# A change to a kernel

A Trainium2 kernel in raw Bass. Each change is traced through the code before it is run; then its result is given, and at the end why.

## The inputs

The reference program's inputs, by name, type and shape:

~~~text
x: float32 [8, 256, 256]
ctx_1024: float32 [8, 256, 256]
mask_Bx1xSxS2_if1: int32 [8, 1, 256, 256]
mask_BxSxS2_if1: int32 [8, 256, 256]
L0_xattn_wq: float32 [256, 256]
L0_xattn_bq: float32 [256]
L0_xattn_wk: float32 [256, 256]
L0_xattn_bk: float32 [256]
L0_xattn_wv: float32 [256, 256]
L0_xattn_bv: float32 [256]
L0_xattn_wo: float32 [256, 256]
L0_xattn_bo: float32 [256]
L0_ffn_W1: float32 [8, 256, 1024]
L0_ffn_b1: float32 [8, 1024]
L0_ffn_W2: float32 [8, 1024, 256]
L0_ffn_b2: float32 [8, 256]
L0_ffn_Wr: float32 [256, 8]
L0_ffn_br: float32 [8]
L1_ffn_w_gate: int32 [768, 256]
L1_ffn_w_up: int32 [768, 256]
L1_ffn_w_down: int32 [256, 768]
L2_xattn_Wq: float32 [256, 256]
L2_xattn_Wkv: float32 [512, 256]
L2_xattn_Wo: float32 [256, 256]
L2_ffn_Wg: float32 [256, 8]
L2_ffn_bg: float32 [8]
L2_ffn_W1: float32 [8, 256, 1024]
L2_ffn_b1: float32 [8, 1024]
L2_ffn_W2: float32 [8, 1024, 256]
L2_ffn_b2: float32 [8, 256]
L3_xattn_Wq: float32 [256, 256]
L3_xattn_bq: float32 [256]
L3_xattn_Wk: float32 [256, 256]
L3_xattn_bk: float32 [256]
L3_xattn_Wv: float32 [256, 256]
L3_xattn_bv: float32 [256]
L3_xattn_Wo: float32 [256, 256]
L3_xattn_bo: float32 [256]
L3_ffn_g_info: float32 [12, 2, 256]
L3_ffn_W_qkv: float32 [256, 768]
L3_ffn_W_proj: float32 [256, 256]
L3_ffn_b_proj: float32 [256]
~~~

## The kernel

This version passes the check below. Parts that the changes do not touch are left out, as marked.

~~~python
from contextlib import ExitStack
import numpy as np
import concourse.bass as bass
from concourse import mybir
F32 = mybir.dt.float32
BF16 = mybir.dt.bfloat16
I32 = mybir.dt.int32
U32 = mybir.dt.uint32
ALU = mybir.AluOpType
ACT = mybir.ActivationFunctionType
AX = mybir.AxisListType
P = 128
B, S, D = 8, 256, 256
# ... lines 14 to 21 left out
BIG = 1.0e30
# ... lines 23 to 28 left out
class Scope:
# ... lines 30 to 34 left out
    def __exit__(self, *what):
        self.blocks.__exit__(*what)
        if what[0] is None:
# ... lines 38 to 44 left out
        return self.ctx.__exit__(*what)
    def sb(self, name, shape, dt=F32):
        return self.ctx.enter_context(self.nc.sbuf_tensor(f"{self.name}_{name}", shape, dt))
# ... lines 48 to 57 left out
class RowStats:
# ... lines 59 to 80 left out
    def root(self, act, g):
# ... lines 82 to 86 left out
        nc.scalar.activation(self.std[:, a:z], self.mv[:, a:z, 1], ACT.Sqrt, bias=self.epst[:, 0:1]).then_inc(self.rooted, 1)
# ... lines 88 to 90 left out
def picked_attention(nc, name, x, ident, ones, rstd, mean, evens, scale, w, ctxT, mask):
    U, HALF = B * STEPS, PER_QT
    NY = U // HALF
    with Scope(nc, name) as s:
# ... lines 95 to 112 left out
        psT = [s.ps(f"psT{i}", [P, 2, 2, P]) for i in range(2)]
# ... lines 114 to 159 left out
        def _(pe):
# ... lines 161 to 187 left out
            def values_made(b):
# ... lines 189 to 191 left out
                for t in range(QT):
                    product(out[:, t, :], [kvT[:, b % 2, c, t * P:t * P + P] for c in range(DC)],
                            [W["wv"][:, c, :] for c in range(DC)], stop=False)
                    mm = nc.tensor.matmul(out[:, t, :], ones[0:1, :], Br["bv"][0:1, :], start=False, stop=True)
# ... lines 196 to 209 left out
            def transposes(u):
# ... lines 211 to 213 left out
                for kc in range(QT):
                    for e in range(2):
                        mm = nc.tensor.transpose(psT[u % 2][:, kc, e, :], prob[:, u % 4, e, kc * P:kc * P + P], ident[:])
# ... lines 217 to 243 left out
            def out_project(y):
                pe.wait_ge(oT_done, y + 1)
                product(psX[:, 1, :], [oT[:, c, :] for c in range(DC)], [W["wo"][:, c, :] for c in range(DC)], stop=False)
                nc.tensor.matmul(psX[:, 1, :], ones[0:1, :], Br["bo"][0:1, :], start=False, stop=False)
# ... lines 248 to 313 left out
        def _(act):
            def normalise(b):
# ... lines 316 to 318 left out
                for t in range(QT):
                    n = b * QT + t
                    last = nc.scalar.activation(xn[:, b % 2, t, :], x[:, n, :], ACT.Identity, bias=offset[:, n:n + 1], scale=rstd[:, n:n + 1])
                last.then_inc(x_norm, 1)
            def read_x(b):
# ... lines 324 to 326 left out
                nc.scalar.activation(xnT[:, b % 2, :, :], made[:], ACT.Copy).then_inc(xT_ev, 1)
            def read_q(b, e):
# ... lines 329 to 331 left out
                for c in range(DC):
                    last = nc.scalar.activation(q2[:, b % 2, e, c, :], made[:, c, :], ACT.Identity, bias=bq2[:, e, c:c + 1],
                                                scale=qscale[:, e:e + 1])
                last.then_inc(q_ev, 1)
            def read_k(b):
# ... lines 337 to 340 left out
                for c in range(DC):
                    last = nc.scalar.activation(kT[:, b % 2, c, :], src[:, c, :], ACT.Identity, bias=Bc["bk"][:, c:c + 1], scale=1.0)
                last.then_inc(k_ev, 1)
            def read_v(b):
# ... lines 345 to 350 left out
                for t in range(QT):
                    heads = vp[:, b % 2, t, :, :].rearrange("p c (h m) -> p c h m", m=P + DK)[:, :, :, 0:DK]
                    last = nc.scalar.activation(heads, src[:, t, :].rearrange("p (c h d) -> p c h d", c=DC, d=DK), ACT.Copy)
                last.then_inc(v_ev, 1)
            def copy_scores(u):
# ... lines 356 to 358 left out
                nc.scalar.activation(raw_sc[:, u % 2, :, :], sc[u % 2][:], ACT.Copy).then_inc(raw_set, 1)
            def exponents(u):
                act.wait_ge(max_done, u + 1)
                nc.scalar.activation(nmax[:, u % 2, :], top8[:, u % 2, :, 0], ACT.Copy, scale=-1.0).then_inc(nmax_set, 1)
# ... lines 363 to 365 left out
                for e in range(2):
                    last = nc.scalar.activation(expd[:, u % 2, e, :], sc_sb[:, u % 4, e, :], ACT.Exp, bias=nmax[:, u % 2, e:e + 1])
                last.then_inc(exp_done, 1)
            def exponents_left(u):
                p, qt, _, _ = place(u)
                act.wait_ge(marked, u + 1)
                for e in range(2):
                    last = nc.scalar.activation(rest[:, u % 2, e, :], left[:, u % 2, e, :], ACT.Exp, bias=nmax[:, u % 2, e:e + 1])
# ... lines 374 to 379 left out
                for e in range(2):
                    last = nc.scalar.activation(top_exp[:, e, :], top8[:, u % 2, e, :], ACT.Exp, bias=nmax[:, u % 2, e:e + 1],
                                                accum_out=rsum[:, y % 2, h + e:h + e + 1])
                last.then_inc(sum_done, 1)
            def copy_transposes(u):
# ... lines 385 to 387 left out
                nc.scalar.activation(probT[:, u % 2, :, :, :].rearrange("p k e q -> p (k e q)"),
                                     psT[u % 2][:].rearrange("p k e q -> p (k e q)"), ACT.Copy).then_inc(pT_done, 1)
            def widen_sums(y):
# ... lines 391 to 393 left out
                nc.scalar.activation(rinv[:], inv[:].unsqueeze(2).to_broadcast([P, H, DK]), ACT.Copy).then_inc(rinv_set, 1)
            def read_sums(y):
# ... lines 396 to 398 left out
                nc.scalar.activation(rT[:].rearrange("p c n -> p (c n)"), psX[:, 0, :], ACT.Copy).then_inc(rT_done, 1)
            def read_out(y):
                act.wait_ge(out_ps, y + 1)
                nc.scalar.activation(x[:, y, :], psX[:, 1, :], ACT.Copy).then_inc(x_done, 1)
# ... lines 403 to 442 left out
        def _(dve):
# ... lines 444 to 492 left out
            nc.vector.tensor_scalar(qscale[:], even[:, 0:2], scale, None, ALU.mult)
            for e in range(2):
                last = nc.vector.tensor_scalar(bq2[:, e, :], Bc["bq"][:], even[:, e:e + 1], scale, ALU.mult, ALU.mult)
# ... lines 496 to 511 left out
def paired_attention(nc, name, x, ident, rstd, mean, evens, scale, w, o_at, ctxT=None, rope=None, groups=None, kv_at=None, x_in=None, store=None):
    NQ, LATE = 4 * B, 5
    LAST = NQ + 11
    with Scope(nc, name) as s:
# ... lines 516 to 519 left out
        stats = RowStats(s, nc, x, rstd, nmean, negative=True) if groups is None else None
# ... lines 521 to 536 left out
        if rope is not None:
            cosT, sinT = s.sb("cosT", [P, S]), s.sb("sinT", [P, S])
            turned = s.sb("turned", [P, 2, DC, S])
        if groups is not None:
            groups, mrow = groups
# ... lines 542 to 553 left out
        bank = [s.ps(f"bank{g}", [P, 2, S]) for g in range(8)]
# ... lines 555 to 566 left out
        n_w = 1 + len(Br) + (4 if groups is not None else 0)
        given = ctxT is not None or kv_at is not None
        n_q = 2 + len(Bc) + (2 if rope is not None else 0)
        turns = [("xT", 0), ("q", 0), ("k", 0), ("v", 0), ("xT", 1)]
        for n in range(LAST):
# ... lines 572 to 575 left out
            if groups is not None:
                turns += [[("rv", b - 1)], [("rf", b - 1), ("rs", b)], [], [("rt", b)]][t]
        most = {"pv": 2 * B, "s1": 4 * NQ, "s2": 4 * NQ}
        turns = [(what, i) for what, i in turns if 0 <= i < most.get(what, B) and (kv_at is None or what not in ("k", "v"))]
        turn_of = {use: i for i, use in enumerate(turns)}
        reader = {"s1": max_done, "s2": exp_done, "xT": xT_ev, "q": q_ev, "k": k_ev, "v": v_ev, "nm": q2_set, "pv": o_ev, "out": x_done}
        if groups is not None:
            reader.update({"rs": rg_exp, "rt": rg_read, "rv": rg_cut, "rf": rg_half})
        def bank_of(what, i):
            return bank[turn_of[what, i] % 8]
        block = s.block()
        @block.sync
        def _(sp):
# ... lines 589 to 619 left out
            if rope is not None:
                sp.dma_start(cosT[:], rope[0]).then_inc(q_in, 16)
                sp.dma_start(sinT[:], rope[1]).then_inc(q_in, 16)
            if groups is not None:
                for e in range(2):
                    for f in range(4):
                        sp.dma_start(mrow[DK * (1 - e) + 1 + f % 2:P:32, f // 2, e, :], groups[f:f + 1, :].to_broadcast([4, TOK]))\
# ... lines 627 to 633 left out
            if groups is not None:
                sp.dma_start(mk[:], groups[2:4, :]).then_inc(m_in, 16)
# ... lines 636 to 641 left out
            if groups is not None:
# ... lines 643 to 662 left out
        @block.tensor
        def _(pe):
            def take(what, i):
                at = turn_of[what, i]
                if at >= 8:
                    pe.wait_ge(reader[turns[at - 8][0]], turns[at - 8][1] + 1)
                return bank[at % 8]
            def product(out, lhs, rhs):
                for c in range(DC):
                    mm = nc.tensor.matmul(out, lhs[c], rhs[c], start=(c == 0), stop=(c == DC - 1))
                return mm
            def busy(out, n):
                keep_busy(nc, out[:].rearrange("p e n -> p (e n)"), ident, n)
            def x_turned(b):
                out = take("xT", b)
                if b == 0 and groups is None:
                    busy(out, 2)
                pe.wait_ge(x_norm, b + 1)
                for c in range(DC):
                    for t in range(QT):
                        mm = nc.tensor.transpose(out[:, c, t * P:t * P + P], xn[:, b % 2, t, c * P:c * P + P], ident[:])
                mm.then_inc(xT_ps, 1)
            def projected(b, what):
                out = take(what, b)
                if b == 0 and what == "q" and groups is None:
                    busy(out, 2)
                if what == "q" or not given:
                    pe.wait_ge(xT_ev, b + 1)
                else:
                    pe.wait_ge(kv_in[b % 2], (b // 2 + 1) * 16)
                src = xnT if what == "q" else kvT
                for o in range(DC):
                    if what == "v":
                        mm = product(out[:, o, :], [kvT[:, b % 2, c, o * P:o * P + P] for c in range(DC)],
                                     [W["wv"][:, c, :] for c in range(DC)])
                    else:
                        mm = product(out[:, o, :], [W["w" + what][:, c, o * P:o * P + P] for c in range(DC)],
                                     [src[:, b % 2, c, :] for c in range(DC)])
                mm.then_inc({"k": k_ps, "q": q_ps, "v": v_ps}[what], 1)
            def scores_1(n):
                b, c, qt = n // 4, n % 4 // 2, n % 2
                out = [take("s1", 4 * n + j) for j in range(4)]
                if n == 0 and rope is not None:
                    busy(out[0], 4)
                if n % 4 == 0:
                    pe.wait_ge(qd_set, b + 1)
                    if kv_at is None:
                        pe.wait_ge(k2_set, b + 1)
                    else:
                        pe.wait_ge(kv_in[b % 3], 32 * (b // 3 + 1))
                for e in (1, 0):
                    for j in range(4):
                        r = slice(32 * j, 32 * j + 32)
                        mm = nc.tensor.matmul(out[j][:, 1 - e, :], qd[r, b % 2, e, c, qt * P:qt * P + P], k2[r, b % 3, e, c, :],
                                              start=True, stop=True)
                        if e == 0:
                            mm.then_inc(s1_done, 1)
            def scores_2(z):
                b, c, kc = z // 4, z % 4 // 2, z % 2
# ... lines 722 to 738 left out
            def values(y):
                b, c = y // 2, y % 2
                out = take("pv", y)
                if y == 2 * B - 1:
                    busy(out, 1)
# ... lines 744 to 753 left out
            def out_project(b):
                out = take("out", b)
                if b == B - 1:
                    busy(out, 8)
                if groups is None:
# ... lines 759 to 794 left out
            for what, there, n in (("q", q_in, n_q), ("k", k_in, 1), ("v", v_in, 1)):
                if kv_at is not None and what != "q":
                    continue
                pe.wait_ge(there, 16 * n)
                projected(0, what)
            x_turned(1)
            pe.wait_ge(w_in, 16 * n_w)
            if groups is not None:
                pe.wait_ge(m_in, 16 * 9)
            for n in range(LAST):
# ... lines 805 to 824 left out
                if groups is not None and t == 0 and 0 <= b - 1 < B:
                    register_values(b - 1)
                if groups is not None and t == 1 and 0 <= b - 1 < B:
                    register_fold(b - 1)
                if groups is not None and t == 1 and b < B:
                    register_scores(b)
                if groups is not None and t == 3 and b < B:
                    register_turns(b)
        @block.gpsimd
        def _(pool):
# ... lines 835 to 859 left out
            def q_parted(b):
                if rope is not None:
# ... lines 862 to 868 left out
                if groups is not None:
# ... lines 870 to 877 left out
            def k_parted(b):
# ... lines 879 to 884 left out
                if groups is not None:
# ... lines 886 to 923 left out
        def _(act):
            def read_x(b):
# ... lines 926 to 931 left out
                nc.scalar.activation(xnT[:, b % 2, :, :], bank_of("xT", b)[:], ACT.Copy).then_inc(xT_ev, 1)
            def read_q(b):
                act.wait_ge(q_ps, b + 1)
                if b >= 2:
                    act.wait_ge(qd_set, b - 1)
                    if groups is not None:
                        act.wait_ge(rg_set, b - 1)
                src = bank_of("q", b)
                if "bq" in Bc:
                    for c in range(DC):
                        last = nc.scalar.activation(qf[:, b % 2, c, :], src[:, c, :], ACT.Identity, bias=bqs[:, c:c + 1], scale=scale)
                else:
                    last = nc.scalar.activation(qf[:, b % 2, :, :], src[:], ACT.Copy, scale=scale)
                last.then_inc(q_ev, 1)
            def read_k(b):
                act.wait_ge(k_ps, b + 1)
                if b >= 2:
                    act.wait_ge(k2_set, b - 1)
                    if groups is not None:
                        act.wait_ge(rg_sc, b - 1)
                src = bank_of("k", b)
                if "bk" in Bc:
                    for c in range(DC):
                        last = nc.scalar.activation(kf[:, b % 2, c, :], src[:, c, :], ACT.Identity, bias=Bc["bk"][:, c:c + 1], scale=1.0)
                else:
                    last = nc.scalar.activation(kf[:, b % 2, :, :], src[:], ACT.Copy)
# ... lines 958 to 965 left out
            def read_values(y):
# ... lines 967 to 969 left out
                nc.scalar.activation(oraw[:, y % 2, :, :], bank_of("pv", y)[:], ACT.Copy).then_inc(o_ev, 1)
            def register_exp(b):
# ... lines 972 to 974 left out
                nc.scalar.activation(rg_e[:], bank_of("rs", b)[0:RG, 0, :], ACT.Exp, bias=rg_nmax[:, 0:1],
# ... lines 976 to 979 left out
            if "bq" in Bc:
                nc.scalar.activation(bqs[:], Bc["bq"][:], ACT.Copy, scale=scale).then_inc(bqs_set, 1)
# ... lines 982 to 989 left out
            for n in range(LAST):
# ... lines 991 to 1002 left out
                if groups is not None and t == 1 and b < B:
                    register_exp(b)
        @block.vector
        def _(dve):
            swap = [i ^ 1 for i in range(32)]
            def read_v(b):
                dve.wait_ge(v_ps, b + 1)
                if b >= 3:
                    dve.wait_ge(pv_ps, 2 * (b - 2))
                    if groups is not None:
# ... lines 1013 to 1118 left out
            if rope is not None:
# ... lines 1120 to 1124 left out
            for n in range(LAST):
                b, t = divmod(n, 4)
                if groups is not None and t == 0 and b < B:
# ... lines 1128 to 1132 left out
                if rope is not None and t == 1 and b + 1 < B:
# ... lines 1134 to 1140 left out
                if groups is not None and t == 0 and 0 <= b - 1 < B:
                    register_cut(b - 1)
                if groups is not None and t == 1 and 0 <= b - 1 < B:
                    register_half(b - 1)
                if groups is not None and t == 1 and b < B:
                    register_max(b)
                if groups is not None and t == 2 and b < B:
                    register_probs(b)
                if groups is not None and t == 3 and b < B:
                    register_read(b)
                if groups is not None and t == 1 and 0 <= (n - 13) // 4 < B:
# ... lines 1152 to 1167 left out
def moe(nc, dma, name, k_top, x, ident, rstd, mean, c, wr, br, table, rows_x, rows_y):
    NB, KT = moe_blocks(k_top), k_top * NT
    rows_y = rows_y[0:P + KT * P + NB * P, :]
    with Scope(nc, name) as s:
# ... lines 1172 to 1190 left out
        ones = s.sb("ones", [P, KT])
# ... lines 1192 to 1201 left out
        psT, psL, psR, psI = (psX, psY[0]), s.ps("psL", [P, 512]), psY[1], psH[0]
        sums, invs = psR[:, 0:2 * KT * E], psI[:].rearrange("p f n -> p (f n)")[:, 0:2 * NB]
        w_in, x_norm, t_done, t_read, l_done, step, hot_done, ranked, exp_in, exp_out = (
            s.sem(n) for n in ("w_in", "x_norm", "t_done", "t_read", "l_done", "step", "hot_done", "ranked", "exp_in", "exp_out"))
# ... lines 1206 to 1230 left out
        def _(pe):
# ... lines 1232 to 1260 left out
            for t in range(NT + 1):
                if t < NT:
# ... lines 1263 to 1265 left out
                    for c_ in range(DC):
                        mm = nc.tensor.transpose(psT[t % 2][:, c_ * P:c_ * P + P], xn[:, t, c_ * P:c_ * P + P], ident[:])
# ... lines 1268 to 1277 left out
            nc.tensor.matmul(sums[:, 0:KT * E], c["before"][:], hot_rows, start=True, stop=True)
            nc.tensor.matmul(sums[:, KT * E:], c["ones"][:], hot_rows, start=True, stop=True).then_inc(ranked, 1)
# ... lines 1280 to 1296 left out
        def _(act):
            def read_t(t):
# ... lines 1299 to 1301 left out
                nc.scalar.activation(xT[:, t % 2, :, :].rearrange("p c n -> p (c n)"), psT[t % 2][:, 0:D], ACT.Copy)\
                    .then_inc(t_read, 1)
            def gelu(j):
# ... lines 1305 to 1307 left out
                for f in range(FC):
                    if f % 4 == 0:
                        act.wait_ge(h_done, 2 * j + f // 4 + 1)
                    nc.scalar.activation(hT[:, p, f, :], psH[2 * p + f // 4][:, f % 4, :], ACT.Gelu,
                                         bias=wt1[:, p, ROW_B1 + f:ROW_B1 + f + 1]).then_inc(g_done, 1)
# ... lines 1313 to 1370 left out
        def _(dve):
            n_steps = [0]
            def then(ins):
                n_steps[0] += 1
                ins.then_inc(step, 1)
                dve.wait_ge(step, n_steps[0])
# ... lines 1377 to 1393 left out
            nc.vector.memset(ones[:], 1.0)
# ... lines 1395 to 1428 left out
            for e in range(E):
                ins = nc.vector.tensor_tensor_scan(incl[:, e, :], ones[:], tot[:, :, e], 0.0, ALU.mult, ALU.add)
# ... lines 1431 to 1434 left out
            then(nc.vector.tensor_tensor_scan(nb_end[:], ones[:, 0:E], nb[:], 0.0, ALU.mult, ALU.add))
# ... lines 1436 to 1480 left out
            for g in range(NT // 4):
                dve.wait_ge(back[g], 16 * k_top)
                for k in range(k_top):
                    for t in range(4 * g, 4 * g + 4):
                        if k:
                            dve.wait_ge(added, 4 * k_top * g + t - 4 * g + 1)
                        nc.vector.scalar_tensor_tensor(out=x[:, t, :], in0=yb[:, k * NT + t, :], scalar=gate[:, k, t:t + 1],
                                                       in1=x[:, t, :], op0=ALU.mult, op1=ALU.add).then_inc(added, 1)
    for p in range(2):
        for counted in (w1_in, w2_in, rows_out):
            counted[p].base += 16 * ((NB + 1 - p) // 2)
    for p in range(4):
        rows_in[p].base += 16 * ((NB + 3 - p) // 4)
KB = 16
WB = S // KB
LAG = 3
SLOTS = S + LAG * (KB - 1)
CH = 16
TOP = 512.0
def alignment(nc, x, ident, rstd, mean, consts, ctx, ctxT, dist, kv_w, k_at, kv_at):
    with Scope(nc, "dtw") as s:
        ctx_sb = s.sb("ctx", [P, NT, D])
        aa = s.sb("aa", [P, NT])
        nmean = s.sb("nmean", [P, NT])
        stats = RowStats(s, nc, x, rstd, nmean, negative=True)
        kv_sb = [s.sb(n, [P, DC, D]) for n in ("kw", "kw_pairs", "vw")]
        kx = s.sb("kx", [P, 2, 2, DC, S])
        vd = s.sb("vd", [P, 2, QT, H, 2 * DK])
        KV_ORDER = list(range(4, B)) + list(range(4))
        xn = s.sb("xn", [P, 2, QT, D])
        xm2, xsq = s.sb("xm2", [P, 2, DC, S]), s.sb("xsq", [P, 2, DC, S])
# ... lines 1512 to 1515 left out
        d = s.sb("d", [P, WB, SLOTS])
        near = s.sb("near", [P, 2, WB])
        r = s.sb("r", [P, 1 + WB, 2 + SLOTS])
        left, dg, uz = (s.sb(n, [P, CH, 1 + SLOTS]) for n in ("left", "dg", "uz"))
        down_at = s.sb("down_at", [P, SLOTS])
        via, v, dv = s.sb("via", [P, 2, SLOTS]), s.sb("v", [P, 2, 1 + SLOTS]), s.sb("dv", [P, SLOTS])
        pick_top, pick = s.sb("pick_top", [B, 2, S]), s.sb("pick", [P, 2, SLOTS])
        entry, mine = s.sb("entry", [B, CH]), s.sb("mine", [P, CH])
        u = s.sb("u", [P, CH + 1])
        spots = s.sb("spots", [P, 2, CH, CH])
        ends = s.sb("ends", [P, 2, QT, B])
        du, side, on = d, (xn, xsq), xm2
        psT = [s.ps(f"psT{i}", [P, 512]) for i in range(2)]
        psD = [s.ps(f"psD{i}", [P, QT, S]) for i in range(2)]
        psB = [s.ps(f"psB{i}", [P, 512]) for i in range(2)]
        psS = [s.ps(f"psS{i}", [P, 512]) for i in range(2)]
        psG, psU, psE, psA = [psT[0], psT[1], psS[0], psS[1]], psB[0], psB[1], psD
        ends_ps = psE[:, 0:2 * QT * B].rearrange("p (k q b) -> p k q b", k=2, q=QT)
        ctx_in, tab_in = s.sem("ctx_in"), s.sem("tab_in")
        a_in, dd_out = [s.sem(f"a_in{p}") for p in range(4)], [s.sem(f"dd_out{p}") for p in range(2)]
        d_first, d_second = [s.sem(f"d_first{k}") for k in range(KB)], s.sem("d_second")
        x_norm, t_done, m2_done, sq_done, b_ps, b_read, d_ps, d2_done, cut, dd_done, aa_done = (
            s.sem(n) for n in ("x_norm", "t_done", "m2_done", "sq_done", "b_ps", "b_read", "d_ps",
                               "d2_done", "cut", "dd_done", "aa_done"))
        corner, pad_set, near_set, step, moved, passed = (
            s.sem(n) for n in ("corner", "pad_set", "near_set", "step", "moved", "passed"))
        col_set = s.sem("col_set")
        chain, row_set, top_ps, walked, entry_ps, inner, spot_set = (
            s.sem(n) for n in ("chain", "row_set", "top_ps", "walked", "entry_ps", "inner", "spot_set"))
        e_done, e_read, sides_set, laid, spread, added = (
            s.sem(n) for n in ("e_done", "e_read", "sides_set", "laid", "spread", "added"))
        kv_w_in, kv_ps, kv_ev, vd_one = (s.sem(n) for n in ("kv_w_in", "kv_ps", "kv_ev", "vd_one"))
# ... lines 1548 to 1551 left out
        def _(sp):
# ... lines 1553 to 1562 left out
            sp.dma_start(down_at[:], consts["down_at"]).then_inc(tab_in, 16)
# ... lines 1564 to 1571 left out
            for k in range(KB):
                sp.dma_start(d[B * k:B * k + B, :, LAG * k:LAG * k + S // 2], dist[:, WB * k:WB * k + WB, 0:S // 2])\
                    .then_inc(d_first[k], 16)
            for k in range(KB):
                sp.dma_start(d[B * k:B * k + B, :, LAG * k + S // 2:LAG * k + S], dist[:, WB * k:WB * k + WB, S // 2:S])\
# ... lines 1577 to 1588 left out
        def _(pe):
            def turn(b):
# ... lines 1591 to 1594 left out
                for c in range(DC):
                    for t in range(QT):
                        mm = nc.tensor.transpose(psT[b % 2][:, c * S + t * P:c * S + t * P + P],
                                                 xn[:, b % 2, t, c * P:c * P + P], ident[:])
                mm.then_inc(t_done, 1)
            def distances(b):
# ... lines 1601 to 1607 left out
                                              start=(c == 0), stop=(c == DC - 1))
                mm.then_inc(d_ps, 1)
                pe.wait_ge(sq_done, b + 1)
                if b >= 2:
                    pe.wait_ge(b_read, b - 1)
                for c in range(DC):
                    mm = nc.tensor.matmul(psB[b % 2][:, 0:S], consts["ones"][:], xsq[:, b % 2, c, :], start=(c == 0),
                                          stop=(c == DC - 1))
                mm.then_inc(b_ps, 1)
            turn(0)
            for b in range(B):
                if b + 1 < B:
                    turn(b + 1)
                distances(b)
            for t in range(LAG, SLOTS):
                pe.wait_ge(step, t - LAG + 1)
                if t >= LAG + 2:
                    pe.wait_ge(passed, t - LAG - 1)
                nc.tensor.matmul(psS[t % 2][:, 0:1], consts["shift"][:], r[:, WB, 2 + t - LAG:3 + t - LAG],
                                 start=True, stop=True).then_inc(moved, 1)
            pe.wait_ge(passed, SLOTS - LAG)
            pe.wait_ge(kv_w_in, 48)
            pe.wait_ge(dd_done, B)
            for i, b in enumerate(KV_ORDER):
                if i >= 4:
                    pe.wait_ge(a_again[i - 4], 16)
                if i >= 2:
                    pe.wait_ge(kv_ev, 3 * (i - 1))
                for w in range(2):
                    for o in range(DC):
                        for c in range(DC):
                            mm = nc.tensor.matmul((psT[i % 2][:, o * S:o * S + S] if w else psD[i % 2][:, o, :]),
                                                  kv_sb[w][:, c, o * P:o * P + P], aT[:, b % 4, c, :],
                                                  start=(c == 0), stop=(c == DC - 1))
                    mm.then_inc(kv_ps, 1)
# ... lines 1643 to 1649 left out
            for n, c in enumerate(range(CH - 1, 0, -1)):
# ... lines 1651 to 1653 left out
                nc.tensor.matmul(psG[g % 4][0:B, n % 2 * S:n % 2 * S + S], consts["chunk_of"][:, c * B:c * B + B],
                                 dv[:, LAG * c:LAG * c + S], start=True, stop=True).then_inc(top_ps, 1)
            pe.wait_ge(walked, CH - 1)
            nc.tensor.matmul(psU[:, 0:CH], consts["batch_rows"][:], entry[:], start=True, stop=True).then_inc(entry_ps, 1)
            pe.wait_ge(spot_set, 2)
            for k in range(2):
                for q in range(QT):
                    mm = nc.tensor.matmul(ends_ps[:, k, q, :], spots[:, k, q * 8:q * 8 + 8, :].rearrange("p c r -> p (c r)"),
                                          consts["batch_of"][:], start=True, stop=True)
# ... lines 1663 to 1673 left out
        def _(pool):
            for b in range(B):
# ... lines 1676 to 1686 left out
                if b == 3:
                    nc.gpsimd.memset(r[:], BIG).then_inc(corner, 1)
# ... lines 1689 to 1693 left out
            nc.gpsimd.memset(entry[:, CH - 1:CH], TOP - S + 0.5).then_inc(col_set, 1)
            nc.gpsimd.memset(vd[:].rearrange("p i t h m -> p (i t h m)"), 1.0).then_inc(vd_one, 1)
        @block.scalar
        def _(act):
            def squares(b):
# ... lines 1699 to 1702 left out
                nc.scalar.activation(xsq[:, b % 2, :, :].rearrange("p c n -> p (c n)"), psT[b % 2][:], ACT.Square)\
                    .then_inc(sq_done, 1)
            def row_norms(b):
# ... lines 1706 to 1708 left out
                nc.scalar.activation(bb[:, b % 2, :], psB[b % 2][:, 0:S], ACT.Copy).then_inc(b_read, 1)
# ... lines 1710 to 1718 left out
                if b < B:
                    for t in range(QT):
                        n = b * QT + t
                        if n >= 2:
                            act.wait_ge(aa_done, n - 1)
                        nc.scalar.activation(junk[:, n % 2, :], ctx_sb[:, n, :], ACT.Square,
                                             accum_out=aa[:, n:n + 1]).then_inc(aa_done, 1)
                    row_norms(b)
                if b + 1 < B:
                    squares(b + 1)
                if b:
                    roots(b - 1)
            act.wait_ge(corner, 2)
            for t in range(LAG, SLOTS):
                act.wait_ge(moved, t - LAG + 1)
                nc.scalar.activation(r[:, 0, 2 + t:3 + t], psS[t % 2][:, 0:1], ACT.Identity,
                                     bias=consts["outside"][:, 0:1], scale=1.0).then_inc(passed, 1)
            for i in range(B):
                if i >= 2:
                    act.wait_ge(kv_out[i % 2], 32 * (i // 2))
                act.wait_ge(kv_ps, 3 * i + 1)
                nc.scalar.activation(kx[:, i % 2, 0, :, :], psD[i % 2][:], ACT.Copy).then_inc(kv_ev, 1)
                act.wait_ge(kv_ps, 3 * i + 2)
                nc.scalar.activation(kx[:, i % 2, 1, :, :].rearrange("p c n -> p (c n)"), psT[i % 2][:], ACT.Copy).then_inc(kv_ev, 1)
                act.wait_ge(kv_ps, 3 * i + 3)
                if i == 0:
                    act.wait_ge(vd_one, 1)
                for t in range(QT):
                    last = nc.scalar.activation(vd[:, i % 2, t, :, 0:DK],
                                                psB[i % 2][:, t * D:t * D + D].rearrange("p (h d) -> p h d", d=DK), ACT.Copy)
                last.then_inc(kv_ev, 1)
            act.wait_ge(e_read, 1)
            for b in range(B):
                if b >= 2:
                    act.wait_ge(laid, b - 1)
                for q in range(QT):
                    for k, sign in enumerate((-4.0, 4.0)):
                        ins = nc.scalar.activation(side[k][:, b % 2, q, :], consts["down"][:], ACT.Relu, bias=ends[:, k, q, b:b + 1],
                                                   scale=sign)
                ins.then_inc(sides_set, 1)
        @block.vector
        def _(dve):
            def minus_two(b):
# ... lines 1762 to 1764 left out
                nc.vector.tensor_scalar(xm2[:, b % 2, :, :].rearrange("p c n -> p (c n)"), psT[b % 2][:], -2.0, None,
# ... lines 1766 to 1777 left out
            stats.moments(dve, 0)
            stats.moments(dve, 1)
            minus_two(0)
            for b in range(B):
                if b + 1 < B:
                    minus_two(b + 1)
                squared(b)
            dve.wait_ge(corner, 2)
            for t in range(SLOTS):
                if t % LAG == 0 and t // LAG < KB:
                    dve.wait_ge(d_first[t // LAG], 16)
                if t == S // 2:
                    dve.wait_ge(d_second, 16 * KB)
                if t:
                    dve.wait_ge(step, t)
                nc.vector.tensor_tensor(near[:, t % 2, :], r[:, 1:1 + WB, 1 + t], r[:, 0:WB, 1 + t], ALU.min)\
                    .then_inc(near_set, 1)
                dve.wait_ge(near_set, t + 1)
                if t >= LAG:
                    dve.wait_ge(passed, t - LAG + 1)
                nc.vector.tensor_tensor_scan(r[:, 1:1 + WB, 2 + t], near[:, t % 2, :], d[:, :, t], r[:, 0, 2 + t:3 + t],
                                             ALU.min, ALU.add).then_inc(step, 1)
            done = [0]
            def then(ins):
                done[0] += 1
                ins.then_inc(chain, 1)
                dve.wait_ge(chain, done[0])
            def flat(t):
                return t.rearrange("p r j -> p (r j)")
            down = consts["down"]
            above, above_left, beside = r[:, 0:WB, 2:], r[:, 0:WB, 1:1 + SLOTS], r[:, 1:1 + WB, 1:1 + SLOTS]
            dve.wait_ge(step, SLOTS)
            dve.wait_ge(tab_in, 16)
            dve.wait_ge(col_set, 5)
            nc.vector.tensor_tensor(dg[:, :, 1:], above_left, above, ALU.is_le)
            then(nc.vector.tensor_tensor(left[:, :, 1:], above, above_left, ALU.min))
            nc.vector.tensor_tensor(left[:, :, 1:], left[:, :, 1:], beside, ALU.is_gt)
            then(nc.vector.scalar_tensor_tensor(out=uz[:, :, 1:], in0=dg[:, :, 1:], scalar=0.75,
                                                in1=down_at[:].unsqueeze(1).to_broadcast([P, CH, SLOTS]), op0=ALU.mult, op1=ALU.add))
            then(nc.vector.tensor_tensor_scan(flat(uz[:]), flat(left[:]), flat(uz[:]), 0.0, ALU.mult, ALU.max))
            then(nc.vector.tensor_copy(v[:, 0, 1:], uz[:, 0, 1:]))
            for n in range(1, CH):
                old = v[:, (n - 1) % 2, :]
                then(nc.vector.tensor_tensor(via[:, 0, :], old[:, 0:SLOTS], dg[:, n, 1:], ALU.mult))
                then(nc.vector.tensor_tensor(via[:, 1, :], via[:, 0, :], old[:, 1:], ALU.max))
                then(nc.vector.tensor_tensor_scan(v[:, n % 2, 1:], left[:, n, 1:], via[:, 1, :], 0.0, ALU.mult, ALU.max))
            exits = v[:, (CH - 1) % 2, :]
            nc.vector.tensor_tensor(dv[:], exits[:, 1:], exits[:, 0:SLOTS], ALU.subtract).then_inc(row_set, 1)
            then(nc.vector.tensor_tensor(du[:], uz[:, :, 1:], uz[:, :, 0:SLOTS], ALU.subtract))
            for n, c in enumerate(range(CH - 1, 0, -1)):
                dve.wait_ge(top_ps, min(n + 2 - n % 2, CH - 1))
# ... lines 1829 to 1834 left out
            nc.vector.scalar_tensor_tensor(out=mine[:], in0=psU[:, 0:CH], scalar=1.0, in1=consts["chunk_is"][:], op0=ALU.mult,
                                           op1=ALU.mult, accum_out=u[:, CH:CH + 1]).then_inc(inner, 1)
            for n in range(CH - 1, -1, -1):
                dve.wait_ge(inner, CH - n)
                nc.vector.scalar_tensor_tensor(out=pick[:, n % 2, :], in0=down_at[:], scalar=u[:, n + 1:n + 2], in1=du[:, n, :],
                                               op0=ALU.is_ge, op1=ALU.mult, accum_out=u[:, n:n + 1]).then_inc(inner, 1)
            dve.wait_ge(inner, CH + 1)
            for k in range(2):
                nc.vector.tensor_tensor(spots[:, k, :, :], u[:, k:k + CH].unsqueeze(1).to_broadcast([P, CH, CH]),
                                        consts["chunk_is"][:].unsqueeze(2).to_broadcast([P, CH, CH]), ALU.mult).then_inc(spot_set, 1)
# ... lines 1845 to 1863 left out
def gated_ffn(nc, name, x, ident, rstd, mean, w_gate, w_up, w_down, k_at, kv_at, rope, evens):
    with Scope(nc, name) as s:
# ... lines 1866 to 1875 left out
        psT, psY = s.ps("psT", [P, 512]), s.ps("psY", [P, QT, D])
# ... lines 1877 to 1886 left out
        def _(sp):
            for q, (n, src) in enumerate((("g", w_gate), ("u", w_up), ("d", w_down))):
                sp.dma_start(raw[n][:], src.rearrange("(c p) n -> p c n", p=P)).then_inc(w_in[q], 16)
            for t, a in ((cosT, rope[0]), (sinT, rope[1]), (even, evens)):
# ... lines 1891 to 1920 left out
        def _(pe):
            def up(b, p, again):
                pe.wait_ge(x_norm, b + 1)
                pe.wait_ge(t_read, b)
                for c in range(DC):
                    for t in range(QT):
                        mm = nc.tensor.transpose(psT[:, c * S + t * P:c * S + t * P + P], xn[:, p, t, c * P:c * P + P], ident[:])
# ... lines 1928 to 1969 left out
        def _(act):
# ... lines 1971 to 1979 left out
            nc.scalar.activation(W["u"][:].rearrange("p c n -> p (c n)"), raw["u"][:].rearrange("p c n -> p (c n)"), ACT.Copy, scale=QSCALE)\
# ... lines 1981 to 1988 left out
        def _(dve):
# ... lines 1990 to 1996 left out
            def transposed(b, p, again):
# ... lines 1998 to 2000 left out
                nc.vector.tensor_copy(xnT[:, p, :, :].rearrange("p c n -> p (c n)"), psT[:]).then_inc(t_read, 1)
# ... lines 2002 to 2044 left out
def find_groups(nc, name, x, ident, ones, rstd, mean, wq, qg, regs, flags, mrow):
    with Scope(nc, name) as s:
# ... lines 2047 to 2061 left out
        psT, psQ = [s.ps(f"psT{i}", [P, DC, S]) for i in range(2)], [s.ps(f"psQ{i}", [P, QT, D]) for i in range(2)]
        psF, psE, psA = s.ps("psF", [P, 512]), s.ps("psE", [P, 512]), s.ps("psA", [P, 512])
        (w_in, off_set, x_norm, t_done, t_read, q_ps, squared, n2_set, multiplied, dot_set, rooted, step, g_in, g_out, e_in, e_turned, e_set, e_out,
         c_done, f_done, r_done, z_set, stored) = (
            s.sem(n) for n in ("w_in", "off_set", "x_norm", "t_done", "t_read", "q_ps", "squared", "n2_set", "multiplied", "dot_set",
                               "rooted", "step", "g_in", "g_out", "e_in", "e_turned", "e_set", "e_out",
# ... lines 2068 to 2078 left out
        def _(pe):
            def turn(b):
# ... lines 2081 to 2083 left out
                for c in range(DC):
                    for t in range(QT):
                        mm = nc.tensor.transpose(psT[b % 2][:, c, t * P:t * P + P], xn[:, b % 2, t, c * P:c * P + P], ident[:])
# ... lines 2087 to 2109 left out
            nc.tensor.matmul(psA[:, 0:2], ones[0:2, :], end_by[:], start=True, stop=True).then_inc(e_out, 1)
# ... lines 2111 to 2113 left out
        def _(act):
            def normalise(b):
# ... lines 2116 to 2118 left out
                for t in range(QT):
                    n = b * QT + t
                    last = nc.scalar.activation(xn[:, b % 2, t, :], x[:, n, :], ACT.Identity, bias=offset[:, n:n + 1], scale=rstd[:, n:n + 1])
                last.then_inc(x_norm, 1)
            def read_t(b):
# ... lines 2124 to 2126 left out
                nc.scalar.activation(xT[:, b % 2, :, :], psT[b % 2][:], ACT.Copy).then_inc(t_read, 1)
# ... lines 2128 to 2136 left out
            def clear(f, e):
                nc.scalar.activation(mrow[:, f, e, :], zero[:], ACT.Copy)
# ... lines 2139 to 2163 left out
        def _(dve):
            n = [0]
            def then(ins):
                n[0] += 1
                ins.then_inc(step, 1)
                dve.wait_ge(step, n[0])
# ... lines 2170 to 2205 left out
            then(nc.vector.scalar_tensor_tensor(out=t1[:], in0=reg[:], scalar=-BIG, in1=sim[:], op0=ALU.mult, op1=ALU.add))
            then(nc.vector.tensor_reduce(ends[:, 0:1], t1[:], AX.X, ALU.max))
            then(nc.vector.scalar_tensor_tensor(out=t1[:], in0=reg[:], scalar=BIG, in1=sim[:], op0=ALU.mult, op1=ALU.add))
# ... lines 2209 to 2219 left out
            then(nc.vector.tensor_tensor(col[:, 0, :], t1[:], reg[:], ALU.max))
            nc.vector.tensor_tensor(t1[:], col[:, 0, :], reg[:], ALU.subtract).then_inc(step, 1)
            n[0] += 1
            then(nc.vector.tensor_scalar(col[:, 1, :], col[:, 0, :], -1.0, 1.0, ALU.mult, ALU.add))
            nc.vector.tensor_scalar(col[:, 2, :], col[:, 1, :], -BIG, None, ALU.mult)
            nc.vector.tensor_scalar(col[:, 3, :], t1[:], -BIG, None, ALU.mult).then_inc(c_done, 1)
            dve.wait_ge(f_done, 1)
            nc.vector.tensor_copy(rows[:], psF[0:4 * NT, 0:P]).then_inc(r_done, 1)
def program(nc, t, out):
    with Scope(nc, "all") as s:
        x = s.sb("x", [P, NT, D])
        ident = s.sb("ident", [P, P])
        rstd, mean = s.sb("rstd", [P, NT]), s.sb("mean", [P, NT])
        consts = {"before": s.sb("before", [P, P]), "ones": s.sb("ones", [P, P]), "iota": s.sb("iota", [P, S]),
                  "lane": s.sb("lane", [P, 1]), "down": s.sb("down", [P, S]), "shift": s.sb("shift", [P, P]),
                  "outside": s.sb("outside", [P, 1]), "chunk_of": s.sb("chunk_of", [P, P]), "chunk_is": s.sb("chunk_is", [P, CH]),
                  "batch_of": s.sb("batch_of", [P, B]), "batch_rows": s.sb("batch_rows", [B, P])}
        NB = moe_blocks(2)
        rows_x = nc.dram_tensor("rows_x", (TOK, D), F32, kind="Internal").ap()
        rows_y = nc.dram_tensor("rows_y", (P + 2 * TOK + NB * P, D), F32, kind="Internal").ap()
        dma = {n: [Counted(s.sem(f"{n}{p}")) for p in range(q)]
               for n, q in (("fetched_w1", 2), ("fetched_w2", 2), ("rows_in", 4), ("rows_out", 2))}
        first, rest = s.sem("first_rows"), s.sem("rest")
        tiles, all_in = RowStats.FIRST, 16 * (1 + len(consts))
        def load_rest(queue):
            queue.dma_start(x[:, tiles:, :], t["x"].rearrange("b (t p) d -> p (b t) d", p=P)[:, tiles:, :]).then_inc(rest, 16)
            for n, a in consts.items():
                queue.dma_start(a[:], t[f"c_{n}"]).then_inc(rest, 16)
        def load_first(queue):
            queue.dma_start(x[:, 0:tiles, :], t["x"].rearrange("b (t p) d -> p (b t) d", p=P)[:, 0:tiles, :]).then_inc(first, 16)
            queue.dma_start(ident[:], t["c_ident"]).then_inc(first, 16)
# ... lines 2251 to 2256 left out
        moe(nc, dma, "l0f", 1, x, ident, rstd, mean, consts, t["L0_wr"], t["L0_br"], (t["L0_table1"], t["L0_table2"]), rows_x, rows_y)
        dist = nc.dram_tensor("dist", (B, S, S), F32, kind="Internal").ap()
        k_at, kv_at = (nc.dram_tensor(n, (B, P, m * S), F32, kind="Internal").ap() for n, m in (("k_at", 4), ("kv_at", 8)))
        alignment(nc, x, ident, rstd, mean, {**consts, "down_at": t["c_down_at"]}, t["ctx"], t["ctxT"], dist,
                  (t["L2_wk"], t["L2_wk_pairs"], t["L2_wv"]), k_at, kv_at)
        gated_ffn(nc, "l1f", x, ident, rstd, mean, t["L1_gate"], t["L1_up"], t["L1_down"], k_at, kv_at, (t["c_cos"], t["c_sin"]), t["c_even"])
        paired_attention(nc, "l2a", x, ident, rstd, mean, t["c_even"], 1.0,
                         weights("L2_", {k: k for k in ("wq", "wo")}), o_at, rope=(t["c_cos"], t["c_sin"]), kv_at=kv_at)
        moe(nc, dma, "l2f", 2, x, ident, rstd, mean, consts, t["L2_wr"], t["L2_br"], (t["L2_table1"], t["L2_table2"]), rows_x, rows_y)
        picked_attention(nc, "l3a", x, ident, consts["ones"], rstd, mean, t["c_even"], DK ** -0.5,
                         weights("L3_", {k: k for k in ("wq", "wk", "wv", "wo", "bq", "bk", "bv", "bo")}), t["ctxT"], t["mask"])
        flags = nc.dram_tensor("flags", (4, TOK), F32, kind="Internal").ap()
        with Scope(nc, "groups") as sg:
            mrow = sg.sb("mrow", [P, 2, 2, TOK])
            find_groups(nc, "l3g", x, ident, consts["ones"], rstd, mean, t["L3f_wq"], t["L3f_guide"], t["c_reg"], flags, mrow)
            w = weights("L3f_", {k: k for k in ("wq", "wk", "wv", "wo", "bo")})
            w.update({k: t[f"c_rg_{k}"] for k in ("sel", "own", "fold", "one")})
            paired_attention(nc, "l3f", x, ident, rstd, mean, t["c_even"], DK ** -0.5, w, o_at, groups=(flags, mrow), store=out)
def kernel(**inputs):
    import concourse.bacc as bacc
    from concourse.bass_utils import run_bass_kernel_spmd
    def c(a):
        return np.ascontiguousarray(a)
    def column(a):
        return c(np.asarray(a).reshape(DC, P).T)
    def rows(a):
        return c(np.broadcast_to(np.asarray(a).reshape(1, -1), (P, np.asarray(a).size)))
    g = {k: np.asarray(v) for k, v in inputs.items()}
    col_of = np.arange(SLOTS)[None, :] - LAG * (np.arange(P)[:, None] // B)
    arrays = {
        "x": c(g["x"]),
        "c_ident": np.eye(P, dtype=np.float32),
        "ctx": c(g["ctx_1024"]),
        "c_before": np.triu(np.ones((P, P), np.float32), 1),
        "c_ones": np.ones((P, P), np.float32),
        "c_iota": c(np.broadcast_to(np.arange(S, dtype=np.float32), (P, S))),
        "c_down": rows(TOP - 0.5 - np.arange(S, dtype=np.float32)),
        "c_shift": np.eye(P, k=B, dtype=np.float32),
        "c_outside": c(np.where(np.arange(P) < B, np.float32(BIG), np.float32(0)).reshape(P, 1)),
        "c_chunk_of": np.eye(P, dtype=np.float32),
        "c_chunk_is": c((np.arange(P)[:, None] // B == np.arange(CH)[None, :]).astype(np.float32)),
        "c_batch_of": c((np.arange(P)[:, None] % B == np.arange(B)[None, :]).astype(np.float32)),
        "c_batch_rows": c((np.arange(P)[None, :] % B == np.arange(B)[:, None]).astype(np.float32)),
        "c_down_at": c(np.where(col_of >= 0, TOP - 0.5 - col_of, -0.75).astype(np.float32)),
        "c_lane": np.arange(P, dtype=np.float32).reshape(P, 1),
        "c_even": c(np.stack([np.arange(P) % 32 < DK, np.arange(P) % 32 >= DK, np.arange(P) % 32 == DK, np.arange(P) % 32 == 0],
                             axis=1).astype(np.float32)),
        "ctxT": c(g["ctx_1024"].reshape(TOK, DC, P).transpose(1, 2, 0)),
    }
    def by_tiles(a):
        return c(a.reshape(DC, 2, 4, DK, D).transpose(0, 2, 3, 1, 4).reshape(D, D))
    for n in ("wq", "wk", "wv"):
        arrays[f"L0_{n}"] = c(g[f"L0_xattn_{n}"].T)
    arrays["L0_wo"] = by_tiles(g["L0_xattn_wo"].T)
# ... lines 2311 to 2315 left out
    kv = g["L2_xattn_Wkv"].reshape(H, 2, DK, D)
    wk, wv = kv[:, 0].reshape(D, D), kv[:, 1].reshape(D, D)
    arrays["L2_wq"], arrays["L2_wk"], arrays["L2_wv"] = c(g["L2_xattn_Wq"].T), c(wk.T), c(wv.T)
    arrays["L2_wk_pairs"] = c(arrays["L2_wk"][:, np.arange(D) ^ 1])
    arrays["L2_wo"] = by_tiles(g["L2_xattn_Wo"].T)
    theta = np.power(np.float32(10000.0), np.float32(2.0) * np.arange(DK // 2, dtype=np.float32) / np.float32(DK))
    ang = (np.arange(S, dtype=np.float32)[:, None] / theta.astype(np.float32)).astype(np.float32)
    sign = np.where(np.arange(P) % 2 == 0, np.float32(-1), np.float32(1))[:, None]
    arrays["c_cos"] = c(np.tile(np.repeat(np.cos(ang), 2, axis=1).T, (P // DK, 1)))
    arrays["c_sin"] = c(np.tile(np.repeat(np.sin(ang), 2, axis=1).T, (P // DK, 1)) * sign)
# ... lines 2326 to 2328 left out
    arrays["mask"] = c(g["mask_BxSxS2_if1"].reshape(B * QT, P, S))
# ... lines 2330 to 2333 left out
    reg = np.zeros((P, NT), np.float32)
    reg[:REG, ::QT] = 1
    arrays["c_reg"] = reg
    head = np.arange(H)
    m = np.arange(RG)
    arrays["c_rg_sel"] = c((np.arange(P)[:, None, None] // DK + np.arange(DC)[None, :, None] * (P // DK)
                            == head[None, None, :]).astype(np.float32))
    arrays["c_rg_own"] = c((m[:, None] // REG == np.arange(D)[None, :] // DK).astype(np.float32))
    arrays["c_rg_fold"] = c((m[:, None] % REG == np.arange(REG)[None, :]).astype(np.float32))
    arrays["c_rg_one"] = c(np.stack([np.zeros(RG), np.ones(RG)]).astype(np.float32))
    for k, wr, br in (("L0", "Wr", "br"), ("L2", "Wg", "bg")):
        w1, b1, w2, b2 = (g[f"{k}_ffn_{n}"] for n in ("W1", "b1", "W2", "b2"))
        arrays[f"{k}_wr"], arrays[f"{k}_br"] = c(g[f"{k}_ffn_{wr}"]), rows(g[f"{k}_ffn_{br}"])
        arrays[f"{k}_table1"] = c(np.concatenate([
            w1.reshape(E, DC, P, F).transpose(0, 2, 1, 3).reshape(E * P, DC * F),
            b1.reshape(E, FC, P).transpose(0, 2, 1).reshape(E * P, FC)], axis=1))
        arrays[f"{k}_table2"] = c(np.concatenate([
            w2.reshape(E, FC, P, D).transpose(0, 2, 1, 3).reshape(E * P, FC * D),
            np.broadcast_to(b2.reshape(E, 1, D), (E, P, D)).reshape(E * P, D)], axis=1))
# ... lines 2353 to 2359 left out
~~~

## The check

Each version is built for the chip and then run in the instruction-level simulator with its race detector on. The run must end, and the outputs must be finite and agree with the reference within bounds. A version can fail by a data race, a semaphore race, a deadlock, NaN or inf, wrong values, a read of memory that it has not written, or a refusal by the build. The simulator fills memory that was never written with NaN and refuses most reads of bytes that still belong to an earlier tile. The race detector takes semaphore waits and drains, with what follows from them, as order. Queue order serves between TensorE's matmuls and transposes, except in the row-tile case below; on another engine it does not order a compute instruction's write after an earlier compute instruction's read, whatever the distance. It also counts as data races, when nothing orders them, two engines on one PSUM bank and 32-partition quadrant, reads included; two matmuls from different row tiles of one tiling mode into one bank and quadrant; and two Pool instructions in which different Q7 cores both read or both write the same 16 partitions, the cores being counted from each operand's start partition. A wait on an engine's compute instruction covers its earlier compute instructions. Most reads of SBUF or PSUM bytes last written under another tensor's name are refused, padding included.

## Change 1, to the kernel above

~~~diff
--- before.py
+++ after.py
@@ -1493,7 +1493,7 @@
         rows_in[p].base += 16 * ((NB + 3 - p) // 4)
 KB = 16
 WB = S // KB
-LAG = 3
+LAG = 2
 SLOTS = S + LAG * (KB - 1)
 CH = 16
 TOP = 512.0
@@ -1529,6 +1529,7 @@
         psD = [s.ps(f"psD{i}", [P, QT, S]) for i in range(2)]
         psB = [s.ps(f"psB{i}", [P, 512]) for i in range(2)]
         psS = [s.ps(f"psS{i}", [P, 512]) for i in range(2)]
+        psC = [psT[0], psT[1], psS[0], psS[1]]
         psG, psU, psE, psA = [psT[0], psT[1], psS[0], psS[1]], psB[0], psB[1], psD
         ends_ps = psE[:, 0:2 * QT * B].rearrange("p (k q b) -> p k q b", k=2, q=QT)
         ctx_in, tab_in = s.sem("ctx_in"), s.sem("tab_in")
@@ -1620,11 +1621,13 @@
                     turn(b + 1)
                 distances(b)
             for t in range(LAG, SLOTS):
+                if t >= LAG + 4:
+                    pe.wait_ge(passed, t - LAG - 3)
+                    pe.wait_ge(step, t - 3)
+                nc.tensor.matmul(psC[t % 4][:, 0:1], consts["outside_row"][:], consts["ones"][0:1, 0:1], start=True, stop=False)
                 pe.wait_ge(step, t - LAG + 1)
-                if t >= LAG + 2:
-                    pe.wait_ge(passed, t - LAG - 1)
-                nc.tensor.matmul(psS[t % 2][:, 0:1], consts["shift"][:], r[:, WB, 2 + t - LAG:3 + t - LAG],
-                                 start=True, stop=True).then_inc(moved, 1)
+                nc.tensor.matmul(psC[t % 4][:, 0:1], consts["shift"][:], r[:, WB, 2 + t - LAG:3 + t - LAG],
+                                 start=False, stop=True).then_inc(moved, 1)
             pe.wait_ge(passed, SLOTS - LAG)
             pe.wait_ge(kv_w_in, 48)
             pe.wait_ge(dd_done, B)
@@ -1731,8 +1734,7 @@
             act.wait_ge(corner, 2)
             for t in range(LAG, SLOTS):
                 act.wait_ge(moved, t - LAG + 1)
-                nc.scalar.activation(r[:, 0, 2 + t:3 + t], psS[t % 2][:, 0:1], ACT.Identity,
-                                     bias=consts["outside"][:, 0:1], scale=1.0).then_inc(passed, 1)
+                nc.scalar.activation(r[:, 0, 2 + t:3 + t], psC[t % 4][:, 0:1], ACT.Copy).then_inc(passed, 1)
             for i in range(B):
                 if i >= 2:
                     act.wait_ge(kv_out[i % 2], 32 * (i // 2))
@@ -1790,13 +1792,15 @@
                     dve.wait_ge(d_second, 16 * KB)
                 if t:
                     dve.wait_ge(step, t)
+                if t > LAG:
+                    dve.wait_ge(passed, t - LAG)
                 nc.vector.tensor_tensor(near[:, t % 2, :], r[:, 1:1 + WB, 1 + t], r[:, 0:WB, 1 + t], ALU.min)\
                     .then_inc(near_set, 1)
                 dve.wait_ge(near_set, t + 1)
                 if t >= LAG:
-                    dve.wait_ge(passed, t - LAG + 1)
-                nc.vector.tensor_tensor_scan(r[:, 1:1 + WB, 2 + t], near[:, t % 2, :], d[:, :, t], r[:, 0, 2 + t:3 + t],
-                                             ALU.min, ALU.add).then_inc(step, 1)
+                    dve.wait_ge(moved, t - LAG + 1)
+                nc.vector.tensor_tensor_scan(r[:, 1:1 + WB, 2 + t], near[:, t % 2, :], d[:, :, t],
+                                             psC[t % 4][:, 0:1] if t >= LAG else r[:, 0, 2 + t:3 + t], ALU.min, ALU.add).then_inc(step, 1)
             done = [0]
             def then(ins):
                 done[0] += 1
@@ -1807,6 +1811,7 @@
             down = consts["down"]
             above, above_left, beside = r[:, 0:WB, 2:], r[:, 0:WB, 1:1 + SLOTS], r[:, 1:1 + WB, 1:1 + SLOTS]
             dve.wait_ge(step, SLOTS)
+            dve.wait_ge(passed, SLOTS - LAG)
             dve.wait_ge(tab_in, 16)
             dve.wait_ge(col_set, 5)
             nc.vector.tensor_tensor(dg[:, :, 1:], above_left, above, ALU.is_le)
@@ -2232,7 +2237,7 @@
         rstd, mean = s.sb("rstd", [P, NT]), s.sb("mean", [P, NT])
         consts = {"before": s.sb("before", [P, P]), "ones": s.sb("ones", [P, P]), "iota": s.sb("iota", [P, S]),
                   "lane": s.sb("lane", [P, 1]), "down": s.sb("down", [P, S]), "shift": s.sb("shift", [P, P]),
-                  "outside": s.sb("outside", [P, 1]), "chunk_of": s.sb("chunk_of", [P, P]), "chunk_is": s.sb("chunk_is", [P, CH]),
+                  "outside_row": s.sb("outside_row", [1, P]), "chunk_of": s.sb("chunk_of", [P, P]), "chunk_is": s.sb("chunk_is", [P, CH]),
                   "batch_of": s.sb("batch_of", [P, B]), "batch_rows": s.sb("batch_rows", [B, P])}
         NB = moe_blocks(2)
         rows_x = nc.dram_tensor("rows_x", (TOK, D), F32, kind="Internal").ap()
@@ -2292,7 +2297,7 @@
         "c_iota": c(np.broadcast_to(np.arange(S, dtype=np.float32), (P, S))),
         "c_down": rows(TOP - 0.5 - np.arange(S, dtype=np.float32)),
         "c_shift": np.eye(P, k=B, dtype=np.float32),
-        "c_outside": c(np.where(np.arange(P) < B, np.float32(BIG), np.float32(0)).reshape(P, 1)),
+        "c_outside_row": c(np.where(np.arange(P) < B, np.float32(BIG), np.float32(0)).reshape(1, P)),
         "c_chunk_of": np.eye(P, dtype=np.float32),
         "c_chunk_is": c((np.arange(P)[:, None] // B == np.arange(CH)[None, :]).astype(np.float32)),
         "c_batch_of": c((np.arange(P)[:, None] % B == np.arange(B)[None, :]).astype(np.float32)),
~~~

### Trace

**1. The diff, hunk by hunk.**
- `LAG` goes from 3 to 2, so `SLOTS` = 256 + 2·15 = 286 (was 301). It sizes `d`, `r`, `left`, `dg`, `uz`, `via`, `v`, `dv`, `pick` and `down_at`.
- `psC = [psT[0], psT[1], psS[0], psS[1]]` is a new list over four existing PSUM tensors.
- PE loop: a K=1 matmul from `outside_row` with `start=True`, then the shift matmul with `start=False`, into `psC[t % 4][:, 0:1]`. Waits on `passed` and `step` move ahead of the first matmul.
- ACT loop: `activation` Copy from `psC[t % 4]` to `r[:, 0, 2+t]`, with no bias.
- DVE loop: a `passed` wait before `near`; the scan waits on `moved` and takes its initial value from `psC[t % 4][:, 0:1]`.
- After the loop: a new DVE wait `passed, SLOTS - LAG`.
- `outside` [P, 1] becomes `outside_row` [1, P], on the device and on the host.

**2. Lag arithmetic.** Does lag 2 still feed each chunk the right row? Chunk k at slot t holds column t − 2k. The shift matmul reads `r[:, WB, 2 + t - LAG]`, which is slot t − 2 of chunk k − 1, column t − 2 − 2(k − 1) = t − 2k. The columns agree. For `d`, the DVE waits `d_first[t // 2]` at even t up to 30, chunk k's first half starting at slot 2k. Second halves start at 2k + 128 ≥ 128, where `d_second` is awaited. The pad lines for `d` are left out.

**3. New operand `outside_row`.** Who fills it? `load_rest` walks `consts.items()` and issues `queue.dma_start(a[:], t[f"c_{n}"])`; the host array is `c_outside_row`, shape (1, P). The number of constants is unchanged, so `all_in` holds. The matmul has lhsT [1, 128] and rhs `ones[0:1, 0:1]`, giving output [128, 1]; K=1 from partition 0 on both sides is consistent. The values are 1e30 for partitions 0–7 and 0 elsewhere. The `np.eye(P, k=B)` shift sends partition k to k + 8 and contributes zero to partitions 0–7. The sum equals the old bias result.

**4. Accumulation bits.** The first matmul has `start=True`, the second `start=False`, on the same column and all four quadrants. The Trainium skill's PSUM page says the first clears the bank's bits and sets its own, so the second adds. The four entries are separate banks, so one slot's clear does not touch another slot's result.

**5. First use of `psT` in the chain.** t=2 uses psS[0], t=3 psS[1], t=4 psT[0], t=5 psT[1]. For t < 6 the first matmul has no new wait. At t=4 it follows PE's earlier wait for t=3, `step` ≥ 2. A step increment from the DVE covers its earlier instructions, including `minus_two` reading `psT`. ACT's `squares` reads of `psT` precede `sq_done`, and `distances(7)` waits `sq_done` 8. The earlier readers are therefore finished.

**6. Reuse of a slot by PE.** At t=6, `passed` ≥ 1 means the ACT copy of t=2 is done, and `step` ≥ 3 means the scan of t=2 is done. At t=150: `passed` ≥ 145 covers the copy of t=146 (146 − 2 + 1 = 145), and `step` ≥ 147 covers the scan of t=146. At t=285: 280 and 282, both for t=281. Every reader of the old contents is ordered before the overwrite.

**7. Liveness.** Could the waits make a cycle? For t=2: PE needs `step` ≥ 1 (scan 0); `moved` 1 then releases ACT and the DVE scan 2. DVE at t=3 needs `passed` ≥ 1, the ACT copy of t=2, which depends on `moved` 1 alone. PE at t=6 needs scan 2 and copy 2. All requirements point to earlier slots, so nothing blocks.

**8. SBUF reads in `near`.** At t=3, `r[:, 0:WB, 4]` includes `r[:, 0, 4]`, written by the ACT copy of t=2, and `passed` ≥ 1 covers it. At t=2 the column is 3, before the first copied column 4, so the memset and corner setup serve. At t=285, `passed` ≥ 283 covers copy 284. After the loop `passed` ≥ 284 covers column 287, read by `above`. That part is ordered.

**9. Is the initial operand legal in PSUM?** The scan's two tensor inputs are `near` and `d`, both in SBUF. The PSUM page's limit of one PSUM tensor input does not count pointer scalars, and ScalarE and VectorE may both read PSUM. No refusal follows.

**10. ACT and DVE on one bank.** What orders the ACT copy of slot t against the DVE scan of slot t? ACT: `act.wait_ge(moved, t - LAG + 1)`, then it reads `psC[t % 4][:, 0:1]`. DVE: `dve.wait_ge(moved, t - LAG + 1)`, then it reads `psC[t % 4][:, 0:1]` as the initial value. For t=2 both wait `moved` ≥ 1 and both read psS[0], partitions 0–127. ACT waits for no `step` of that slot. The DVE's `passed` wait before `near` is `t - LAG`, skipped at t=2; at t=3 it is 1, covering copy 2 but not copy 3. At t=150 it is 148, covering copies through t=149, while copy 150 is number 149. At t=285 it is 283, and copy 285 is number 284. So at every slot from 2 to 285 the two reads of one bank and all four quadrants are unordered. The PSUM page says that read against read by ScalarE and VectorE in one bank and quadrant collides, and the check counts it. The old code had only ACT on that bank; the DVE read the value from SBUF after `passed`.

**11. After the chain.** PE waits `passed` ≥ 284, then the key/value loop writes `psT[0]` at i=0, w=1. Scan 284 reads psT[0] (284 % 4 = 0). PE's last `step` wait is 284, which covers scan 283. Copy 285 needs only `moved` 284, so `passed` 284 says nothing of scan 284. The `dd_done` increments are not printed, but no printed wait there covers scan 284. A second unordered pair is likely, met later.

**12. Weighing.** The arithmetic, the constant and the slot reuse hold, and no cycle appears. The fault first met is at t=2: ACT's Copy and the DVE scan are released by the same `moved` increment onto the same PSUM bank, with no wait between them, on every schedule. The values would probably be right, but the race detector is forecast to report a bank conflict between ScalarE and VectorE on psS[0].

Verdict before the run: it fails with a data race (chance of passing: 4 in 100).

### Result

The version failed with a data race.

~~~text
PsumBankConflict: PSUM bank conflict (core 0): DVE READ(dtw_psS0) and the earlier Activation READ(dtw_psS0) both use PSUM bank 6, partitions 0-31, and nothing orders them: the earlier instruction is Activation instruction #444 and engine DVE is only synchronized with Activation instructions through #443.
Prior Instruction I-6686 : ACT Activation wait:S[dtw_moved]>=1 out=[dt.float32@dtw_r_set+4:[[4896, 128], [1, 1]]] in=[dt.float32@dtw_psS0_set:[[512, 128], [1, 1]], 0, 1, 0] func=ActivationFunctionType.Copy  update:S[dtw_passed]++1
Current Instruction I-7482 : DVE TensorScalarPtr wait:S[dtw_moved]>=1 out=[dt.float32@dtw_r_set+292:[[4896, 128], [288, 16]]] in=[dt.float32@dtw_near_set:[[32, 128], [1, 16]], dt.float32@dtw_psS0_set:[[512, 128], [1, 1]], dt.float32@dtw_d_set+2:[[4576, 128], [286, 16]]] op0=AluOpType.min reverse0=False op1=AluOpType.add reverse1=False apply_transpose=False is_tensor_scalar_addr=False is_scalar_tensor_tensor=True is_tensor_tensor_scan=True negate_second_output=False  update:S[dtw_step]++1
~~~

## Trying a fix

Step 10: `dtw_psS0`, bank 6, Activation #444 against the DVE scan, both released by `dtw_moved` >= 1. ACT needs its own bank; a `step` wait there would delay `near`. `psB` is free after `b_read`. Step 11's missing `step` wait is added too.

~~~diff
--- before.py
+++ after.py
@@ -1621,13 +1621,19 @@
                     turn(b + 1)
                 distances(b)
+            pe.wait_ge(b_read, B)
             for t in range(LAG, SLOTS):
+                if t >= LAG + 2:
+                    pe.wait_ge(passed, t - LAG - 1)
                 if t >= LAG + 4:
-                    pe.wait_ge(passed, t - LAG - 3)
                     pe.wait_ge(step, t - 3)
-                nc.tensor.matmul(psC[t % 4][:, 0:1], consts["outside_row"][:], consts["ones"][0:1, 0:1], start=True, stop=False)
+                for out in (psC[t % 4], psB[t % 2]):
+                    nc.tensor.matmul(out[:, 0:1], consts["outside_row"][:], consts["ones"][0:1, 0:1], start=True, stop=False)
                 pe.wait_ge(step, t - LAG + 1)
-                nc.tensor.matmul(psC[t % 4][:, 0:1], consts["shift"][:], r[:, WB, 2 + t - LAG:3 + t - LAG],
-                                 start=False, stop=True).then_inc(moved, 1)
+                for out in (psC[t % 4], psB[t % 2]):
+                    mm = nc.tensor.matmul(out[:, 0:1], consts["shift"][:], r[:, WB, 2 + t - LAG:3 + t - LAG],
+                                          start=False, stop=True)
+                mm.then_inc(moved, 1)
             pe.wait_ge(passed, SLOTS - LAG)
+            pe.wait_ge(step, SLOTS)
             pe.wait_ge(kv_w_in, 48)
             pe.wait_ge(dd_done, B)
@@ -1735,5 +1741,5 @@
             for t in range(LAG, SLOTS):
                 act.wait_ge(moved, t - LAG + 1)
-                nc.scalar.activation(r[:, 0, 2 + t:3 + t], psC[t % 4][:, 0:1], ACT.Copy).then_inc(passed, 1)
+                nc.scalar.activation(r[:, 0, 2 + t:3 + t], psB[t % 2][:, 0:1], ACT.Copy).then_inc(passed, 1)
             for i in range(B):
                 if i >= 2:
~~~

The scan alone reads `psC` and the copy alone reads `psB`, so no bank has two readers. At slot t, `passed` >= t - 3 covers copy t - 2 before `psB[t % 2]` is rewritten, and `step` >= t - 3 covers scan t - 4. All counts point to earlier slots, so no cycle appears. The remaining risk lies in the left-out padding lines under a lag of 2; a pass is likely. Chance of passing: 85 in 100.

The patched version passed the check.

The run confirms the patch (not run on a chip): the fault is cured, with the scan of a slot still free of ACT's copy of that slot. Given up: two more matmuls per slot, PE's `passed` lead cut from four slots to two, and any overlap of the key/value loop with the last scans. That "`psB` is free after `b_read`" partly rests on left-out lines. Neither that wait nor `step, SLOTS` was tested alone.

## Why change 1 failed

The rule stands in the check's text and the Trainium skill's PSUM page: two engines on one bank and 32-partition quadrant conflict when nothing orders them, reads included. Before the change, `passed` sent the DVE to SBUF, so ACT alone read the bank.

A run on a chip could go wrong: the page measured such reads as raising `PSUM_COLLISION` and mostly returning wrong data. One `moved` increment releases both reads, so they can overlap (not run).

The trace in hindsight. Step 10 decided it, and its counts hold: at t = 150, `passed` 148 against copy number 149; at t = 285, 283 against 284.

Step 1 is false in "Waits on `passed` and `step` move ahead of the first matmul": `step, t - 3` is new, and `step, t - LAG + 1` keeps its place ahead of the shift matmul, so it now stands between the two.

Step 11's second pair recounts (`step` ≥ 284 covers scan 283, scan 284 reads `psT[0]`), but rests partly on the left-out `dd_done` lines. It missed the same gap for scan 285 on `psT[1]`. The patched version closes both with `pe.wait_ge(step, SLOTS)`; no run showed either as a race. The result settles step 9: the PSUM scalar operand was built.

To carry over. When an operand is moved from an SBUF copy to the PSUM bank the copy is made from, check whether another engine still reads that bank with nothing ordering the two reads; ScalarE and VectorE reads of one bank and quadrant need an order too, or a bank or quadrant each.
